# A change to a kernel

A Trainium2 kernel in raw Bass. Each change is traced through the code before it is run; then its result is given, and at the end why.

## The inputs

From the reference program:

~~~python
kernel_name = 'mk_gps_d1_gnn_r8_85a073'
~~~

The reference program's inputs, by name, type and shape:

~~~text
x: float32 [1250, 1024]
src: int32 [41250]
dst: int32 [41250]
L0_gnn_W: float32 [1024, 1024]
L0_gnn_b: float32 [1024]
L0_mix_Wq: float32 [1024, 1024]
L0_mix_bq: float32 [1024]
L0_mix_Wk: float32 [1024, 1024]
L0_mix_bk: float32 [1024]
L0_mix_Wv: float32 [1024, 1024]
L0_mix_bv: float32 [1024]
L0_mix_Wo: float32 [1024, 1024]
L0_mix_bo: float32 [1024]
L0_ffn_w1_w: float32 [512, 1024]
L0_ffn_w1_s: float32 [512]
L0_ffn_w2_w: float32 [512, 1024]
L0_ffn_w2_s: float32 [512]
L0_ffn_h1_w: float32 [512, 512]
L0_ffn_h1_s: float32 [512]
L0_ffn_h2_w: float32 [512, 512]
L0_ffn_h2_s: float32 [512]
L0_ffn_w3_w: float32 [1024, 512]
L0_ffn_w3_s: float32 [1024]
~~~

## The kernel

This version passes the check below. Parts that the changes do not touch are left out, as marked.

~~~python
from contextlib import ExitStack
import concourse.bass as bass
from concourse import mybir
F32 = mybir.dt.float32
F32R = mybir.dt.float32r
BF16 = mybir.dt.bfloat16
F16 = mybir.dt.float16
I32 = mybir.dt.int32
U16 = mybir.dt.uint16
I16 = mybir.dt.int16
ALU = mybir.AluOpType
ACT = mybir.ActivationFunctionType
AX = mybir.AxisListType
RMAX = bass.bass_isa.ReduceOp.max
P = 128
N = 1250
D = 1024
HID = 512
E = 41250
NT = -(-N // P)
KD = D // P
KH = HID // P
HALF = 512
NCH = -(-E // P)
ROWS_P, ROWS_T = 108, 3
NCH_PAD = 336
STATIC_CHUNKS = 6
EXTRA_CHUNKS = 2
EX_COL = 64
PAIRS = STATIC_CHUNKS // 2
OH_BUFS = 3
KEY_BUFS = 4
WIN = 16
WCOLS = WIN * NT
NWIN = NT * P // WIN
WPT = P // WIN
CHUNKS = [(0, 418), (418, 416), (834, 416)]
RING = 10
STAGE = 3
WO_BUFS = 4
PH_BUFS = 3
XR_BUFS = 3
EXACT_COUNT = 4096
LN_EPS = 1e-5
DEN_EPS = 1e-6
NEVER = 2000
BIG = 400.0
KV0, Q0, G0, M0, A0, B0, C0, D0, E0 = 0, 32, 48, 64, 72, 80, 88, 92, 96
NSLICE = 104
GATED = [(2 * s + f, c) for s in range(2) for c in range(3) for f in range(2)]
def rows(t):
    return min(P, N - t * P)
# ... lines 53 to 71 left out
UNIT = units()
NBANK = 3
SLAB_END = {KV0 + KD * s + KD - 1: UNIT["kv", s, NT - 1] for s in range(4)}
SLAB_END.update({Q0 + KD - 1: UNIT["q", 3, 2], Q0 + 2 * KD - 1: UNIT["q", 7, 2]})
SLAB_END.update({G0 + KD * (h + 1) - 1: UNIT["h", h, NT - 1] for h in range(2)})
SLAB_END.update({M0 + KD - 1: UNIT["mix", 0, NT - 1], A0 + KD - 1: UNIT["b", 1, 2], B0 + KD - 1: UNIT["b", 3, 2],
                 C0 + KH - 1: UNIT["g1", KH - 1, 2], D0 + KH - 1: UNIT["g2", KH - 1, 2]})
def windows_of(step):
    if 10 <= step < 40:
        g, j = divmod(step - 10, 3)
        return list(range(8 * g + 3 * j, 8 * g + min(3 * j + 3, 8)))
    return []
def sums_of(step):
    return step + 1 + (step + 1) // NT
def tile_ended(step):
    return [w // WPT for w in windows_of(step) if w % WPT == WPT - 1]
def build(nc, x, src_cols, dst_cols, dst_rows, wslices, wo, bkv, bq, gb, bo, scales, w3s, out):
    with ExitStack() as ctx:
        def sb(name, shape, dt, where=ctx):
            return where.enter_context(nc.sbuf_tensor(name, shape, dt))
        def sem(name):
            return ctx.enter_context(nc.semaphore(name))
        PS = ctx.enter_context(nc.psum_tensor("PS", [P, 8, 512], F32))
        act_t = sb("act_t", [P, 2, KD, N], F32R)
        ring = sb("ring", [P, RING, 2, 512], F32R)
        stage = sb("stage", [P, STAGE, 512], F32)
        ident = sb("ident", [P, P], F32)
        ones = sb("ones", [P, P], F32)
        st_blk = sb("st_blk", [P, KD, P], F32)
        dinv = sb("dinv", [P, NT], F32)
        deg = sb("deg", [P, 4, NT], F32)
        bq_sb = sb("bq_sb", [P, KD], F32)
        scl = sb("scl", [P, 4, KH], F32)
        stats = sb("stats", [P, 2, 12], F32)
        mv = sb("mv", [P, 2, 2], F32)
        ln = sb("ln", [P, 2, 6], F32)
        cmx = sb("cmx", [P, 16], F32)
        big_i = sb("big_i", [P, 1], I32)
        more_i = sb("more_i", [P, 1], I32)
# ... lines 111 to 174 left out
        phin_d = nc.dram_tensor("phin_d", [KD, P, N], F32, kind="Internal").ap()
        ct_d = nc.dram_tensor("ct_d", [NT, P, NT * P], U16, kind="Internal").ap()
        x1_d = nc.dram_tensor("x1_d", [N, D], F32, kind="Internal").ap()
        x2_d = nc.dram_tensor("x2_d", [N, D], F32, kind="Internal").ap()
        acc_full = sem("acc_full")
        acc_free = [sem(f"acc_free{b}") for b in range(NBANK)]
        stage_in = [sem(f"stage_in{i}") for i in range(STAGE)]
        w_hi = sem("w_hi")
        w_ready = sem("w_ready")
# ... lines 184 to 213 left out
        csum_ready = sem("csum_ready")
        deg_done = sem("deg_done")
        ct_stored = [sem(f"ct_stored{i}") for i in range(2)]
        ex_ready = sem("ex_ready")
# ... lines 218 to 225 left out
        phin_stored = [sem(f"phin_stored{i}") for i in range(2)]
        root_deg = sem("root_deg")
        deg_copied = sem("deg_copied")
        dinv_ready = sem("dinv_ready")
        cmx_ready = sem("cmx_ready")
        cmx_all = sem("cmx_all")
        big_ready = sem("big_ready")
# ... lines 233 to 259 left out
        def bank(i):
            return i % NBANK
        def wait_read(eng, i):
            eng.wait_ge(acc_free[bank(i)], i // NBANK + 1)
        def wait_full(eng, i):
            eng.wait_ge(acc_full, i + 1)
        def slice_ready(k):
            return k + 1 if k < M0 else k + 1 - KD
        def wait_released(eng, k):
            if k in SLAB_END:
                wait_full(eng, SLAB_END[k])
            else:
                eng.wait_ge(w_used, k + 1 - sum(e < k for e in SLAB_END))
        def slot(k):
            return k % RING
        def xrows(d, t):
            return d[t * P:t * P + rows(t), :]
        block = ctx.enter_context(nc.Block())
        @block.sync
        def _(sp):
            sp.dma_start(xrow[:, 0, :], xrows(x, 0)).then_inc(x_in[0], 16)
            sp.dma_start(xrow[:, 1, :], xrows(x, 1)).then_inc(x_in[1], 16)
            sp.dma_start(e_src[:], src_cols).then_inc(edges_in, 16)
            sp.dma_start(e_dst[:], dst_cols).then_inc(edges_in, 16)
            sp.dma_start(d_rows[0:ROWS_P], dst_rows).then_inc(edges_in, 16)
            for s in range(2):
                sp.dma_start(kvb[:, s, :], bkv[s:s + 1, :].to_broadcast([P, 512])).then_inc(kvb_in[s], 16)
            sp.dma_start(bq_sb[:], bq).then_inc(small_in, 16)
# ... lines 288 to 291 left out
            def kvb_load(s):
                sp.wait_ge(s_done, (NT + 1) * (s - 1))
                sp.dma_start(kvb[:, s % 2, :], bkv[s:s + 1, :].to_broadcast([P, 512])).then_inc(kvb_in[s % 2], 16)
            def phin_store(f):
                sp.wait_ge(phin_ready, 3 * (f + 1))
                sp.dma_start(phin_d[f], phiq[:, f % 2, :]).then_inc(phin_stored[f % 2], 16)
            def keys_load(dt):
                if dt == 0:
                    sp.wait_ge(bounds_ready, 1)
                    sp.wait_ge(keys_ready, 1)
                if dt >= KEY_BUFS:
                    sp.wait_ge(kcur_ready, dt - KEY_BUFS + 1)
                for j in range(WPT):
                    w = WPT * dt + j
                    first = sp.value_load(bounds[0:1, w:w + 1], min_val=0, max_val=NCH)
                    sp.dma_start(kraw[:, dt % KEY_BUFS, j], keys[:, bass.ds(first, STATIC_CHUNKS), :]).then_inc(keys_got[dt], 16)
            for dt in range(KEY_BUFS):
                keys_load(dt)
            for step in range(64):
                if step in (NT + 1, 2 * NT + 1):
                    kvb_load(step // NT + 1)
                for dt in (tile_ended(step - 1) if step >= 1 else []):
                    sp.wait_ge(ct_ready, dt + 1)
                    sp.dma_start(ct_d[dt], ctile[:, dt % 2].rearrange("p a b -> p (a b)")).then_inc(ct_stored[dt % 2], 16)
# ... lines 316 to 323 left out
            def ctu_load(i):
                if i >= 2:
                    sp.wait_ge(clo_ready, i - 1)
                sp.dma_start(ctu[:, i % 2].rearrange("p a b -> p (a b)"), ct_d[i % NT]).then_inc(ctu_in[i % 2], 16)
            def xh_load(i):
                half, t = divmod(i, NT)
                if i >= 2:
                    sp.wait_ge(x1_stored[i % 2], 16 * (i // 2))
                sp.dma_start(xh[0:rows(t), i % 2, :],
                             x[t * P:t * P + rows(t), half * 512:half * 512 + 512]).then_inc(xh_in[i % 2], 16)
            def gb_load(half):
                if half:
                    sp.wait_ge(x1_ready, NT)
                cols = slice(half * 512, half * 512 + 512)
                sp.dma_start(gb_sb[:, 0, :], gb[:, cols].to_broadcast([P, 512])).then_inc(gb_in, 16)
                sp.dma_start(gb_sb[:, 1, :], bo[:, cols].to_broadcast([P, 512])).then_inc(gb_in, 16)
            def wo_load(i):
                half, p = divmod(i, KD)
                if i >= WO_BUFS:
                    wait_full(sp, UNIT["m", (i - WO_BUFS) // KD, (i - WO_BUFS) % KD])
                sp.dma_start(wo_sb[:, i % WO_BUFS, :], wo[p, :, half * 512:half * 512 + 512]).then_inc(wo_in[i % WO_BUFS], 16)
            def ph_load(i):
                if i >= PH_BUFS:
                    sp.wait_ge(ph_lo, i - PH_BUFS + 1)
                f, c = divmod(i, 3)
                o, n = CHUNKS[c]
                sp.dma_start(ph_in[:, i % PH_BUFS, 0:n], phin_d[f, :, o:o + n]).then_inc(ph_loaded[i % PH_BUFS], 16)
# ... lines 351 to 407 left out
            def y_load(t):
                if t >= XR_BUFS:
                    sp.wait_ge(y_stored[t % XR_BUFS], 16 * (t // XR_BUFS))
                sp.dma_start(xr[0:rows(t), t % XR_BUFS, :], xrows(x2_d, t)).then_inc(y_in[t % XR_BUFS], 16)
# ... lines 412 to 418 left out
                sp.dma_start(xrows(out, t), xr[0:rows(t), t % XR_BUFS, :]).then_inc(y_stored[t % XR_BUFS], 16)
                if t + XR_BUFS < NT:
                    y_load(t + XR_BUFS)
            for b in range(XR_BUFS):
                sp.wait_ge(y_stored[b], 16 * len(range(b, NT, XR_BUFS)))
        @block.gpsimd
        def _(pool):
            chain = [0]
            def link(ins):
                chain[0] += 1
                ins.then_inc(pool_chain, 1)
                pool.wait_ge(pool_chain, chain[0])
            slices = list(range(M0)) + list(range(A0, NSLICE))
            def load(n):
                pool.dma_start(stage[:, n % STAGE, :], wslices[n]).then_inc(stage_in[n % STAGE], 16)
            for n in range(STAGE):
                load(n)
            link(nc.gpsimd.memset(ident[:], 0.0))
            nc.gpsimd.affine_select(out=ident[:], in_=ident[:], compare_op=ALU.not_equal, fill=1.0, base=0,
                                    pattern=[[-1, P]], channel_multiplier=1).then_inc(consts, 1)
            def split(n):
                k = slices[n]
                pool.wait_ge(stage_in[n % STAGE], 16 * (n // STAGE + 1))
                if k >= RING:
                    wait_released(pool, k - RING)
                nc.gpsimd.tensor_copy(ring[:, slot(k), 0, :], stage[:, n % STAGE, :]).then_inc(w_hi, 1)
                pool.wait_ge(w_hi, n + 1)
                nc.gpsimd.tensor_tensor(ring[:, slot(k), 1, :], stage[:, n % STAGE, :],
                                        ring[:, slot(k), 0, :].bitcast(F32), ALU.subtract).then_inc(w_ready, 1)
                if n + STAGE < len(slices):
                    pool.wait_ge(w_ready, n + 1)
                    load(n + STAGE)
            for n in range(8):
                split(n)
            nc.gpsimd.memset(ones[:], 1.0).then_inc(consts, 1)
            nc.gpsimd.memset(st_blk[:], 0.0).then_inc(consts, 1)
            nc.gpsimd.iota(iota_i[:], [[1, WCOLS]], base=0, channel_multiplier=0).then_inc(consts, 1)
            nc.gpsimd.iota(d_id[:, 0, :], [[1, ROWS_T]], base=1, channel_multiplier=ROWS_T,
                           allow_small_or_imprecise_dtypes=True).then_inc(consts, 1)
            nc.gpsimd.iota(d_id[:, 1, :], [[-1, ROWS_T]], base=int(BIG), channel_multiplier=-ROWS_T,
                           allow_small_or_imprecise_dtypes=True).then_inc(consts, 1)
            nc.gpsimd.iota(thr[:], [[WIN, NWIN]], base=0, channel_multiplier=0,
                           allow_small_or_imprecise_dtypes=True).then_inc(consts, 1)
            pool.wait_ge(score_ready, 1)
            nc.gpsimd.partition_all_reduce(sall[:], smax[:], P, RMAX).then_inc(bounds_max, 1)
            for n in range(8, 58):
                split(n)
            pool.wait_ge(cmx_ready, 1)
            nc.gpsimd.partition_all_reduce(cmx[:, 12:13], cmx[:, 11:12], P, RMAX).then_inc(cmx_all, 1)
            for n in range(58, len(slices)):
                split(n)
        @block.scalar
        def _(act):
            def ln_root(i):
                act.wait_ge(var_ready, i + 1)
                nc.scalar.activation(ln[0:rows(i % NT), i % 2, 1:2], ln[0:rows(i % NT), i % 2, 0:1],
                                     ACT.Sqrt).then_inc(std_ready, 1)
            def ln_apply(i):
                t = i % NT
                r = rows(t)
                act.wait_ge(rstd_ready, i + 1)
                if i >= 2:
                    act.wait_ge(tr_done, 2 * (i - 1))
                if i < NT:
                    to, of = xn[0:r, i % 2, :], xrow[0:r, i % 2, :]
                else:
                    to, of = xn2[0:r, i % 2, :], xr[0:r, i % XR_BUFS, :]
                nc.scalar.activation(to, of, ACT.Identity, bias=ln[0:r, i % 2, 5:6],
                                     scale=ln[0:r, i % 2, 4:5]).then_inc(xn_ready, 1)
            def transposed_hi(i):
                t = i % NT
                for g in range(2):
                    act.wait_ge(tr_done, 2 * i + g + 1)
                    nc.scalar.activation(
                        act_t[:, 0, 4 * g:4 * g + 4, t * P:t * P + rows(t)],
                        PS[:, 5 + g, :].rearrange("p (a b) -> p a b", a=4)[:, :, 0:rows(t)],
                        ACT.Copy).then_inc(tr_hi, 1)
            def adj_out(w):
                dt, j = divmod(w, WPT)
                act.wait_ge(adj_done, w + 1)
                if j == 0 and dt >= 2:
                    act.wait_ge(ct_stored[dt % 2], 16 * (dt // 2))
                    act.wait_ge(csum_ready, dt - 1)
                nc.scalar.activation(
                    ctile[:, dt % 2, :, j * WIN:(j + 1) * WIN],
                    PS[:, 5 + w % 2, 0:WCOLS].rearrange("p (a b) -> p b a", a=WIN),
                    ACT.Copy).then_inc(cnt_ready, 1)
            for i in range(2):
                ln_root(i)
                ln_apply(i)
            transposed_hi(0)
            for step in range(40):
                r = rows(step % NT)
                if step < 8:
                    ln_root(step + 2)
                    ln_apply(step + 2)
                if step < 9:
                    transposed_hi(step + 1)
                counted = windows_of(step - 1) if step else []
                for w in counted[:1]:
                    adj_out(w)
                act.wait_ge(kmin_ready, step + 1)
                nc.scalar.activation(kexp[0:r, step % 2, :], kmin[0:r, step % 2, :], ACT.Exp).then_inc(kexp_ready, 1)
                u = UNIT["kv", step // NT, step % NT]
                if step >= 2:
                    act.wait_ge(s_done, sums_of(step - 2))
                nc.scalar.activation(vt[0:r, step % 2, :], PS[0:r, bank(u), 256:512],
                                     ACT.Copy).then_inc(acc_free[bank(u)], 1)
                for w in counted[1:]:
                    adj_out(w)
            for w in windows_of(39):
                adj_out(w)
            act.wait_ge(s_done, sums_of(39))
            act.wait_ge(consts, 3)
            s_ps = PS[:, 3:5, :].rearrange("p a (b c) -> p (a b) c", c=P)
            for g in range(2):
                o = slice(64 * g, 64 * g + 64)
                nc.scalar.activation(st_blk[o, :, o], s_ps[o, :, o], ACT.Copy).then_inc(st_ready, 1)
            for i in range(2):
                u = UNIT["z", i]
                wait_full(act, u)
                act.wait_ge(z_cleared, 1)
                z_ps = PS[:, bank(u), :].rearrange("p (a b) -> p a b", a=4)
                nc.scalar.activation(zblk[0:64, 4 * i:4 * i + 4, 0:64], z_ps[0:64, :, 0:64], ACT.Copy)
                nc.scalar.activation(zblk[64:P, 4 * i:4 * i + 4, 64:P], z_ps[64:P, :, 64:P],
                                     ACT.Copy).then_inc(acc_free[bank(u)], 1)
            act.wait_ge(small_in, 32)
            for i in range(24):
                f, c = divmod(i, 3)
                n = CHUNKS[c][1]
                u = UNIT["q", f, c]
                act.wait_ge(qmin_ready, i + 1)
                if i >= 2:
                    act.wait_ge(phiq_ready, i - 1)
                nc.scalar.activation(qexp[:, i % 2, 0:n], qmin[:, i % 2, 0:n], ACT.Exp).then_inc(qact_ready, 1)
                nc.scalar.activation(qrel[:, i % 2, 0:n], PS[:, bank(u), 0:n], ACT.Relu,
                                     bias=bq_sb[:, f:f + 1]).then_inc(acc_free[bank(u)], 1)
                if i:
                    for w in windows_of(40 + i - 1):
                        adj_out(w)
            def h_out(half, t):
                u = UNIT["h", half, t]
                wait_full(act, u)
                if half:
                    wait_full(act, UNIT["agg", 0, NT - 1])
                nc.scalar.activation(hs[0:rows(t), 0, t, :], PS[0:rows(t), bank(u), :], ACT.Copy,
                                     scale=dinv[0:rows(t), t:t + 1]).then_inc(hs_hi, 1)
            def cf_out(i):
                act.wait_ge(ctu_in[i % 2], 16 * (i // 2 + 1))
                if i >= 2:
                    wait_full(act, UNIT["agg", (i - 2) // NT, (i - 2) % NT])
                nc.scalar.activation(cf[:, i % 2], ctu[:, i % 2], ACT.Copy).then_inc(cf_ready, 1)
            act.wait_ge(deg_copied, 1)
            nc.scalar.activation(deg[:, 1, :], deg[:, 0, :], ACT.Sqrt).then_inc(root_deg, 1)
            act.wait_ge(dinv_ready, 1)
            for b in range(2):
                act.wait_ge(ct_stored[b], 16 * NT // 2)
            for t in range(NT):
                h_out(0, t)
                if t in (6, 8):
                    cf_out((t - 6) // 2)
            for t in range(NT - 1):
                cf_out(t + 2)
            for t in range(NT):
                h_out(1, t)
                if t == 2:
                    cf_out(NT + 1)
            def m_out(half, p):
                u = UNIT["m", half, p]
                wait_full(act, u)
                to = m1[:, 0, p, :] if half else ring[:, slot(M0 + p), 0, :]
                nc.scalar.activation(to, PS[:, bank(u), :], ACT.Copy).then_inc(m_hi, 1)
            wait_full(act, UNIT["h", 1, NT - 1])
            for p in range(KD):
                m_out(0, p)
            def ph_split(i):
                f, c = divmod(i, 3)
                o, n = CHUNKS[c]
                act.wait_ge(ph_loaded[i % PH_BUFS], 16 * (i // PH_BUFS + 1))
                nc.scalar.activation(act_t[:, 0, f, o:o + n], ph_in[:, i % PH_BUFS, 0:n], ACT.Copy).then_inc(ph_hi, 1)
            for t in range(NT):
                for i in range(3 * t, min(3 * t + 3, 3 * KD)):
# ... lines 601 to 606 left out
            for t in range(NT):
                ln_root(NT + t)
                if t >= 1:
                    transposed_hi(NT + t - 1)
                ln_apply(NT + t)
            for i, (f, c) in enumerate(GATED):
                o, n = CHUNKS[c]
# ... lines 614 to 621 left out
                wait_read(act, UNIT["b", f, c])
                nc.scalar.activation(hid_t[:, 0, f, o:o + n], hb[:, i % 2, 0:n], ACT.Copy).then_inc(hid_hi, 1)
            for g in range(2):
                for i in range(12):
# ... lines 626 to 637 left out
                    to = hid_t if g else act_t
                    nc.scalar.activation(to[:, 0, f, o:o + n], hb[:, i % 2, 0:n], ACT.Copy).then_inc(g_hi, 1)
        @block.vector
        def _(dve):
            chain = [0]
            def link(ins):
                chain[0] += 1
                ins.then_inc(dve_chain, 1)
                dve.wait_ge(dve_chain, chain[0])
            def ln_stats(i):
                t = i % NT
                r = rows(t)
                src = xrow[0:r, i % 2, :] if i < NT else xr[0:r, i % XR_BUFS, :]
                for g in range(2):
                    link(dve.bn_stats(stats[0:r, i % 2, 6 * g:6 * g + 6], src[:, 512 * g:512 * g + 512]))
                link(dve.bn_aggr(mv[0:r, i % 2, :], stats[0:r, i % 2, :]))
                dve.tensor_scalar(ln[0:r, i % 2, 0:1], mv[0:r, i % 2, 1:2], LN_EPS, None,
                                  ALU.add).then_inc(var_ready, 1)
            def newton(v, root, y, tmp, tmp2, last):
                link(dve.reciprocal(y, root))
                link(dve.tensor_tensor(tmp, y, y, ALU.mult))
                link(dve.tensor_tensor(tmp2, tmp, v, ALU.mult))
                link(dve.tensor_scalar(tmp, tmp2, -0.5, 1.5, ALU.mult, ALU.add))
                return dve.tensor_tensor(last, y, tmp, ALU.mult)
            def ln_finish(i):
                r = rows(i % NT)
                c = [ln[0:r, i % 2, j:j + 1] for j in range(6)]
                dve.wait_ge(std_ready, i + 1)
                dve.wait_ge(var_ready, i + 1)
                link(newton(c[0], c[1], c[2], c[3], c[5], c[4]))
                dve.scalar_tensor_tensor(c[5], mv[0:r, i % 2, 0:1], -1.0, c[4], ALU.mult, ALU.mult).then_inc(rstd_ready, 1)
            def transposed_lo(i):
                t = i % NT
                for g in range(2):
                    dve.wait_ge(tr_hi, 2 * i + g + 1)
                    o = slice(t * P, t * P + rows(t))
                    dve.tensor_tensor(act_t[:, 1, 4 * g:4 * g + 4, o],
                                      PS[:, 5 + g, :].rearrange("p (a b) -> p a b", a=4)[:, :, 0:rows(t)],
                                      act_t[:, 0, 4 * g:4 * g + 4, o].bitcast(F32), ALU.subtract).then_inc(tr_lo, 1)
            def edge_list():
                dve.wait_ge(edges_in, 48)
# ... lines 679 to 695 left out
                for t in range(ROWS_T):
# ... lines 697 to 700 left out
                    link(dve.tensor_scalar(lo, lo, d_id[a, 1, t:t + 1], None, ALU.mult))
                dve.tensor_reduce(smax[a].rearrange("p (a b) -> p a b", a=2), score[a], AX.X, ALU.max).then_inc(score_ready, 1)
            def edge_bounds():
                dve.wait_ge(bounds_max, 1)
                link(dve.tensor_scalar(smax[:, 0:NWIN], sall[:, 0:NWIN], -1.0, BIG, ALU.mult, ALU.add))
                link(dve.tensor_scalar(smax[:, 0:NWIN], smax[:, 0:NWIN], float(NCH), None, ALU.min))
                link(dve.tensor_copy(bounds[:, 0:NWIN], smax[:, 0:NWIN]))
                link(dve.tensor_copy(bounds[:, NWIN:], sall[:, NWIN:]))
                link(dve.tensor_tensor(smax[:, 0:NWIN], sall[:, NWIN:], smax[:, 0:NWIN], ALU.subtract))
                link(dve.tensor_reduce(cmx[:, 14:15], smax[:, 0:NWIN], AX.X, ALU.max))
                dve.tensor_scalar(more_i[:], cmx[:, 14:15], 0.0, None, ALU.max).then_inc(bounds_ready, 1)
            def first_chunk(w):
                return dve.value_load(bounds[0:1, w:w + 1], min_val=0, max_val=NCH)
            def end_chunk(w):
                return dve.value_load(bounds[0:1, NWIN + w:NWIN + w + 1], min_val=0, max_val=NCH + 1)
            trips = dve.alloc_register("extra_trips")
            dve.reg_mov(trips, 0)
            def group_keys(dt):
                dve.wait_ge(keys_got[dt], 16 * WPT)
                dve.tensor_tensor(kcur[:, dt % 2], kraw[:, dt % KEY_BUFS].rearrange("p w c k -> p w k c"),
                                  key_off[:, WPT * dt:WPT * (dt + 1), :].unsqueeze(3).to_broadcast([P, WPT, 2, STATIC_CHUNKS]),
                                  ALU.add).then_inc(kcur_ready, 1)
                dve.wait_ge(kcur_ready, dt + 1)
# ... lines 724 to 730 left out
                def pairs(k, n):
                    return k.rearrange("p (a b) -> p a b", b=2).unsqueeze(2).to_broadcast([P, PAIRS, n, 2])
                def count(n):
                    return iota_2[:, 0:n, :].unsqueeze(1).to_broadcast([P, PAIRS, n, 2])
# ... lines 735 to 737 left out
            def extra_counts(dt, more):
                with dve.If(more > STATIC_CHUNKS):
                    for j in range(WPT):
# ... lines 741 to 744 left out
                        with dve.If(end > first + STATIC_CHUNKS):
                            with dve.Fori(first + STATIC_CHUNKS, end, EXTRA_CHUNKS) as c:
                                for k in range(EXTRA_CHUNKS):
                                    at = bass.ds(c + k, 1)
                                    dve.tensor_scalar(ex_src[:, k, :], iota_c[:, 0:P], keys[:, at, 0], None, ALU.is_equal)
                                    ins = dve.tensor_scalar(ex_dst[:, k, :], iota_c[:], keys[:, at, 1], float(-WCOLS * w),
                                                            ALU.subtract, ALU.is_equal)
                                ins.then_inc(ex_ready, 1)
                                dve.reg_add(trips, trips, 1)
# ... lines 754 to 757 left out
            def count_tile(dt, more):
                dve.wait_ge(cnt_ready, WPT * (dt + 1))
                extra_counts(dt, more)
                c = ctile[:, dt % 2, dt, :]
                dve.tensor_tensor(c, c, ident_u[:], ALU.add).then_inc(ct_ready, 1)
                dve.wait_ge(ct_ready, dt + 1)
                if dt >= 2:
                    dve.wait_ge(deg_done, dt - 1)
                link(dve.tensor_tensor(cadd[:, 0:5], ctile[:, dt % 2, 0:5], ctile[:, dt % 2, 5:10], ALU.add))
                link(dve.tensor_tensor(cadd[:, 5:7], cadd[:, 0:2], cadd[:, 2:4], ALU.add))
                link(dve.tensor_tensor(cadd[:, 7], cadd[:, 5], cadd[:, 6], ALU.add))
                dve.tensor_tensor(csum[:, dt % 2, :], cadd[:, 7], cadd[:, 4], ALU.add).then_inc(csum_ready, 1)
                dve.wait_ge(csum_ready, dt + 1)
                link(dve.tensor_reduce(cmx[:, dt:dt + 1], csum[:, dt % 2, :], AX.X, ALU.max))
            for i in range(2):
                dve.wait_ge(x_in[i % 2], 16)
# ... lines 774 to 778 left out
            for step in range(40):
# ... lines 780 to 797 left out
                if step == 10:
                    dve.wait_ge(bounds_ready, 1)
                    dve_more = dve.value_load(more_i[0:1, 0:1], min_val=0, max_val=NCH + 1)
                for w in windows_of(step)[:1]:
                    window(w)
                dve.wait_ge(kexp_ready, step + 1)
                if step >= 2:
                    dve.wait_ge(s_done, sums_of(step - 2))
                dve.scalar_tensor_tensor(phik[0:r, b, :], kb[0:r, b, :], 0.0, kexp[0:r, b, :],
                                         ALU.max, ALU.add).then_inc(phik_ready, 1)
                dve.wait_ge(phik_ready, step + 1)
                z = ksum[0:r, 256 * s:256 * s + 256]
                if t == 0:
                    dve.tensor_copy(z, phik[0:r, b, :]).then_inc(ksum_ready, 1)
                else:
                    dve.tensor_tensor(z, z, phik[0:r, b, :], ALU.add).then_inc(ksum_ready, 1)
                for w in windows_of(step)[1:]:
                    window(w)
                for dt in (tile_ended(step - 1) if step >= 1 else []):
                    count_tile(dt, dve_more)
                dve.wait_ge(ksum_ready, step + 1)
            for dt in tile_ended(39):
                count_tile(dt, dve_more)
            wait_full(dve, UNIT["z", 0])
            dve.memset(zblk[:], 0.0).then_inc(z_cleared, 1)
            dve.wait_ge(small_in, 32)
            def q_out(i):
                f, c = divmod(i, 3)
                o, n = CHUNKS[c]
                u = UNIT["q", f, c]
                wait_full(dve, u)
                dve.tensor_scalar(qmin[:, i % 2, 0:n], PS[:, bank(u), 0:n], bq_sb[:, f:f + 1], 0.0,
                                  ALU.add, ALU.min).then_inc(qmin_ready, 1)
                dve.wait_ge(qact_ready, i + 1)
                wait_read(dve, u)
                if f >= 2 and c == 0:
                    dve.wait_ge(phin_stored[f % 2], 16 * (f // 2))
                dve.tensor_tensor(phiq[:, f % 2, o:o + n], qexp[:, i % 2, 0:n], qrel[:, i % 2, 0:n],
                                  ALU.add).then_inc(phiq_ready, 1)
            def den_out(i):
                f, c = divmod(i, 3)
                o, n = CHUNKS[c]
                dve.wait_ge(den_done, i + 1)
                dve.tensor_scalar(rec[:, i % 2, 0:n], PS[:, 3 + i % 2, 0:n], DEN_EPS, None, ALU.add).then_inc(den_read, 1)
                dve.wait_ge(den_read, i + 1)
                link(dve.reciprocal(rec[:, i % 2, 0:n], rec[:, i % 2, 0:n]))
                dve.tensor_tensor(phiq[:, f % 2, o:o + n], phiq[:, f % 2, o:o + n], rec[:, i % 2, 0:n],
                                  ALU.mult).then_inc(phin_ready, 1)
            for i in range(24):
                q_out(i)
                if i >= 3:
                    den_out(i - 3)
            link(dve.tensor_reduce(cmx[:, 11:12], cmx[:, 0:NT], AX.X, ALU.max))
            dve.tensor_copy(cmx[:, 13:14], cmx[:, 11:12]).then_inc(cmx_ready, 1)
            link(dve.memset(deg[:], 1.0))
            dve.wait_ge(deg_done, NT)
            last = rows(NT - 1)
            link(dve.tensor_copy(deg[:, 0, 0:NT - 1], PS[:, 7, 0:NT - 1]))
            dve.tensor_copy(deg[0:last, 0, NT - 1:NT], PS[0:last, 7, NT - 1:NT]).then_inc(deg_copied, 1)
            dve.wait_ge(root_deg, 1)
            newton(deg[:, 0, :], deg[:, 1, :], deg[:, 2, :], deg[:, 3, :], deg[:, 1, :], dinv[:]).then_inc(dinv_ready, 1)
            dve.wait_ge(dinv_ready, 1)
            dve.wait_ge(cmx_all, 1)
            dve.tensor_copy(big_i[:], cmx[:, 12:13]).then_inc(big_ready, 1)
            def h_lo(half, t):
                r = rows(t)
                u = UNIT["h", half, t]
                dve.wait_ge(hs_hi, NT * half + t + 1)
                dve.scalar_tensor_tensor(hs[0:r, 1, t, :], PS[0:r, bank(u), :], dinv[0:r, t:t + 1],
                                         hs[0:r, 0, t, :].bitcast(F32), ALU.mult, ALU.subtract).then_inc(acc_free[bank(u)], 1)
            def c_lo(i):
                dve.wait_ge(cf_ready, i + 1)
                if i >= 1:
                    wait_full(dve, UNIT["agg", (i - 1) // NT, (i - 1) % NT])
                dve.tensor_tensor(clo[:], ctu[:, i % 2], cf[:, i % 2].bitcast(F32), ALU.subtract).then_inc(clo_ready, 1)
            def agg_out(i):
                half, t = divmod(i, NT)
# ... lines 875 to 879 left out
                a = xh[0:r, i % 2, :]
                dve.scalar_tensor_tensor(gt[0:r, :], PS[0:r, bank(u), :], dinv[0:r, t:t + 1], gb_sb[0:r, 0, :],
                                         ALU.mult, ALU.add).then_inc(acc_free[bank(u)], 1)
                wait_read(dve, u)
                link(dve.scalar_tensor_tensor(a, gt[0:r, :], 0.0, a, ALU.max, ALU.add))
                dve.tensor_tensor(a, a, gb_sb[0:r, 1, :], ALU.add).then_inc(x1_ready, 1)
            for t in range(NT):
# ... lines 887 to 895 left out
            def m_lo(half, p):
                u = UNIT["m", half, p]
                dve.wait_ge(m_hi, KD * half + p + 1)
                if half:
                    to, hi = m1[:, 1, p, :], m1[:, 0, p, :]
                else:
                    to, hi = ring[:, slot(M0 + p), 1, :], ring[:, slot(M0 + p), 0, :]
                dve.tensor_tensor(to, PS[:, bank(u), :], hi.bitcast(F32), ALU.subtract).then_inc(acc_free[bank(u)], 1)
            for p in range(KD):
                m_lo(0, p)
            for t in range(NT):
                for i in range(3 * t, min(3 * t + 3, 3 * KD)):
# ... lines 908 to 910 left out
                    dve.tensor_tensor(act_t[:, 1, f, o:o + n], ph_in[:, i % PH_BUFS, 0:n],
                                      act_t[:, 0, f, o:o + n].bitcast(F32), ALU.subtract).then_inc(ph_lo, 1)
                agg_out(NT + t)
                if t + 1 < NT:
                    c_lo(NT + t + 1)
            def mix_out(i):
                half, t = divmod(i, NT)
                r = rows(t)
                u = UNIT["mix", half, t]
                wait_full(dve, u)
                dve.wait_ge(xr_in[i], 32 if half else 16)
                a = xr[0:r, i % XR_BUFS, 512 * half:512 * half + 512]
                dve.tensor_tensor(a, PS[0:r, bank(u), :], a, ALU.add).then_inc(acc_free[bank(u)], 1)
                wait_read(dve, u)
# ... lines 925 to 937 left out
            for i, (f, c) in enumerate(GATED):
# ... lines 939 to 945 left out
                dve.tensor_tensor(hid_t[:, 1, f, o:o + n], hb[:, i % 2, 0:n], hid_t[:, 0, f, o:o + n].bitcast(F32),
                                  ALU.subtract).then_inc(hid_lo, 1)
            for j in range(24):
                g, i = divmod(j, 12)
# ... lines 950 to 954 left out
                dve.tensor_tensor(to[:, 1, f, o:o + n], hb[:, i % 2, 0:n], to[:, 0, f, o:o + n].bitcast(F32),
                                  ALU.subtract).then_inc(g_lo, 1)
            dve.wait_ge(w3s_in, 16)
            for t in range(NT):
# ... lines 959 to 969 left out
        def _(pe):
            def open_unit(u):
                if u >= NBANK:
                    pe.wait_ge(acc_free[bank(u)], u // NBANK)
                return bank(u)
# ... lines 975 to 987 left out
            def node_rows(hl, k, t):
                return act_t[:, hl, k, t * P:t * P + rows(t)]
            def gemm_rows(u, t, k0, first, last):
                b = open_unit(u)
                out_ap = PS[0:rows(t), b, :]
                for k in range(KD):
                    if first:
                        pe.wait_ge(w_ready, slice_ready(k0 + k))
                    pe.matmul(out_ap, node_rows(0, k, t), ring[:, slot(k0 + k), 0, :], start=(k == 0), stop=False)
                    pe.matmul(out_ap, node_rows(1, k, t), ring[:, slot(k0 + k), 0, :], start=False, stop=False)
                    ins = pe.matmul(out_ap, node_rows(0, k, t), ring[:, slot(k0 + k), 1, :], start=False, stop=(k == KD - 1))
                    if last and k < KD - 1:
                        ins.then_inc(w_used, 1)
                ins.then_inc(acc_full, 1)
# ... lines 1002 to 1023 left out
            def window(w):
                b = 5 + w % 2
                o = w % OH_BUFS
                pe.wait_ge(onehot, w + 1)
                if w >= 2:
                    pe.wait_ge(cnt_ready, w - 1)
                for j in range(STATIC_CHUNKS):
                    ins = pe.matmul(PS[:, b, 0:WCOLS], oh_src[:, o, j // 2, :, j % 2], oh_dst[:, o, j // 2, :, j % 2],
                                    start=(j == 0), stop=(j == STATIC_CHUNKS - 1))
                ins.then_inc(adj_done, 1)
            def extra_counts(dt, more):
                with pe.If(more > STATIC_CHUNKS):
                    for w in range(WPT * dt, WPT * (dt + 1)):
                        first = pe.value_load(bounds[0:1, w:w + 1], min_val=0, max_val=NCH)
                        end = pe.value_load(bounds[0:1, NWIN + w:NWIN + w + 1], min_val=0, max_val=NCH + 1)
                        with pe.If(end > first + STATIC_CHUNKS):
                            with pe.Fori(first + STATIC_CHUNKS, end, EXTRA_CHUNKS):
# ... lines 1041 to 1045 left out
                                ins.then_inc(ex_used, 1)
            def degree(dt, more):
                extra_counts(dt, more)
                pe.wait_ge(csum_ready, dt + 1)
                pe.matmul(PS[0:rows(dt), 7, dt:dt + 1], csum[:, dt % 2, 0:rows(dt)], ones[:, 0:1],
                          start=True, stop=True).then_inc(deg_done, 1)
            pe_more = None
            pe.wait_ge(consts, 1)
            transpose_tile(0)
            for step in range(40):
# ... lines 1056 to 1058 left out
                if step == 10:
                    pe.wait_ge(bounds_ready, 1)
                    pe_more = pe.value_load(more_i[0:1, 0:1], min_val=0, max_val=NCH + 1)
                if s == 0:
                    pe.wait_ge(tr_lo, 2 * (t + 1))
                gemm_rows(UNIT["kv", s, t], t, KV0 + KD * s, t == 0, t == NT - 1)
                counted = windows_of(step - 1) if step >= 1 else []
                for w in counted[:2]:
                    window(w)
                if step >= 1:
                    kv_sum(step - 1)
                for w in counted[2:]:
                    window(w)
                for dt in (tile_ended(step - 2) if step >= 2 else []):
                    degree(dt, pe_more)
            for w in windows_of(39):
                window(w)
            kv_sum(39)
            for dt in tile_ended(38):
                degree(dt, pe_more)
            pe.wait_ge(consts, 2)
            pe.wait_ge(ksum_ready, 40)
            for i in range(2):
                u = UNIT["z", i]
                b = open_unit(u)
                for j in range(4):
                    ins = pe.matmul(PS[:, b, P * j:P * (j + 1)], ksum[:, P * (4 * i + j):P * (4 * i + j + 1)], ones[:],
                                    start=True, stop=True)
                ins.then_inc(acc_full, 1)
            def gemm_cols(u, f, c, k0, nk, x_t, first, last):
                o, n = CHUNKS[c]
                b = open_unit(u)
                out_ap = PS[:, b, 0:n]
                for k in range(nk):
                    if first:
                        pe.wait_ge(w_ready, slice_ready(k0 + k))
                    w = [ring[:, slot(k0 + k), hl, f * P:(f + 1) * P] for hl in range(2)]
                    pe.matmul(out_ap, w[0], x_t[:, 0, k, o:o + n], start=(k == 0), stop=False)
                    pe.matmul(out_ap, w[0], x_t[:, 1, k, o:o + n], start=False, stop=False)
                    ins = pe.matmul(out_ap, w[1], x_t[:, 0, k, o:o + n], start=False, stop=(k == nk - 1))
                    if last and k < nk - 1:
                        ins.then_inc(w_used, 1)
                ins.then_inc(acc_full, 1)
            def denominator(i):
                f, c = divmod(i, 3)
                o, n = CHUNKS[c]
                for j in range(2):
                    wait_read(pe, UNIT["z", j])
                pe.wait_ge(st_ready, 2)
                pe.wait_ge(phiq_ready, i + 1)
                if i >= 2:
                    pe.wait_ge(den_read, i - 1)
                pe.matmul(PS[:, 3 + i % 2, 0:n], zblk[:, f, :], phiq[:, f % 2, o:o + n],
                          start=True, stop=True).then_inc(den_done, 1)
            for i in range(24):
                f, c = divmod(i, 3)
                gemm_cols(UNIT["q", f, c], f % 4, c, Q0 + KD * (f // 4), KD, act_t, f % 4 == 0 and c == 0,
                          f % 4 == 3 and c == 2)
                if i >= 3:
                    denominator(i - 3)
                if i == 0:
                    for dt in tile_ended(39):
                        degree(dt, pe_more)
            pe_big = None
            for half in range(2):
                for t in range(NT):
                    u = UNIT["h", half, t]
                    gemm_rows(u, t, G0 + KD * half, t == 0, t == NT - 1)
                    if half == 0 and t < 3:
                        denominator(21 + t)
                if half:
                    for p in range(KD):
                        u = UNIT["m", 0, p]
                        b = open_unit(u)
                        pe.wait_ge(st_ready, 2)
# ... lines 1134 to 1161 left out
            def mix(half, t):
                u = UNIT["mix", half, t]
                b = open_unit(u)
                out_ap = PS[0:rows(t), b, :]
                for k in range(KD):
                    m = [m1[:, hl, k, :] if half else ring[:, slot(M0 + k), hl, :] for hl in range(2)]
                    pe.matmul(out_ap, node_rows(0, k, t), m[0], start=(k == 0), stop=False)
                    pe.matmul(out_ap, node_rows(1, k, t), m[0], start=False, stop=False)
                    ins = pe.matmul(out_ap, node_rows(0, k, t), m[1], start=False, stop=(k == KD - 1))
                    if half == 0 and t == NT - 1 and k < KD - 1:
                        ins.then_inc(w_used, 1)
                ins.then_inc(acc_full, 1)
# ... lines 1174 to 1191 left out
            for i, (f, c) in enumerate(GATED):
                k0 = A0 if f < 2 else B0
                o, n = CHUNKS[c]
                pe.wait_ge(tr_lo, 2 * NT + 2 * (-(-(o + n) // P)))
# ... lines 1196 to 1209 left out
            for t in range(NT):
                for h in range(2):
# ... lines 1212 to 1214 left out
                    for k in range(KH):
                        s = slot(E0 + KH * h + k)
                        if t == 0:
                            pe.wait_ge(w_ready, slice_ready(E0 + KH * h + k))
                        lhs = [hid_t[:, hl, k, t * P:t * P + rows(t)] for hl in range(2)]
                        pe.matmul(out_ap, lhs[0], ring[:, s, 0, :], start=(k == 0), stop=False)
# ... lines 1221 to 1223 left out
_OUT = ((N, D), "float32")
def kernel(**inputs):
# ... lines 1226 to 1258 left out
    for name, v in a.items():
        v = np.ascontiguousarray(v)
        arrays[f"in_{name}_dram"] = v
        args.append(nc.dram_tensor(f"in_{name}_dram", v.shape, mybir.dt.from_np(v.dtype), kind="ExternalInput").ap())
    args.append(nc.dram_tensor("out_0_dram", _OUT[0], F32, kind="ExternalOutput").ap())
# ... lines 1264 to 1267 left out
~~~

## The check

Each version is built for the chip and then run in the instruction-level simulator with its race detector on. The run must end, and the outputs must be finite and agree with the reference within bounds. A version can fail by a data race, a semaphore race, a deadlock, NaN or inf, wrong values, a read of memory that it has not written, or a refusal by the build. The simulator fills memory that was never written with NaN and refuses most reads of bytes that still belong to an earlier tile.

## Change 1, to the kernel above

~~~diff
--- before.py
+++ after.py
@@ -36,7 +36,10 @@
 WPT = P // WIN
 CHUNKS = [(0, 418), (418, 416), (834, 416)]
 RING = 10
-STAGE = 3
+STAGE = 4
+HI_ACT = 64
+LO_POOL = 10
+LO_DVE = 40
 WO_BUFS = 4
 PH_BUFS = 3
 XR_BUFS = 3
@@ -272,6 +275,20 @@
                 eng.wait_ge(w_used, k + 1 - sum(e < k for e in SLAB_END))
         def slot(k):
             return k % RING
+        slices = list(range(M0)) + list(range(A0, NSLICE))
+        def weight_hi(eng, copy, n):
+            k = slices[n]
+            eng.wait_ge(stage_in[n % STAGE], 16 * (n // STAGE + 1))
+            if k >= RING:
+                wait_released(eng, k - RING)
+            copy(ring[:, slot(k), 0, :], stage[:, n % STAGE, :]).then_inc(w_hi, 1)
+        def weight_lo(eng, n):
+            k = slices[n]
+            eng.wait_ge(w_hi, n + 1)
+            if n:
+                eng.wait_ge(w_ready, n)
+            eng.tensor_tensor(ring[:, slot(k), 1, :], stage[:, n % STAGE, :],
+                              ring[:, slot(k), 0, :].bitcast(F32), ALU.subtract).then_inc(w_ready, 1)
         def xrows(d, t):
             return d[t * P:t * P + rows(t), :]
         block = ctx.enter_context(nc.Block())
@@ -428,7 +445,6 @@
                 chain[0] += 1
                 ins.then_inc(pool_chain, 1)
                 pool.wait_ge(pool_chain, chain[0])
-            slices = list(range(M0)) + list(range(A0, NSLICE))
             def load(n):
                 pool.dma_start(stage[:, n % STAGE, :], wslices[n]).then_inc(stage_in[n % STAGE], 16)
             for n in range(STAGE):
@@ -436,20 +452,16 @@
             link(nc.gpsimd.memset(ident[:], 0.0))
             nc.gpsimd.affine_select(out=ident[:], in_=ident[:], compare_op=ALU.not_equal, fill=1.0, base=0,
                                     pattern=[[-1, P]], channel_multiplier=1).then_inc(consts, 1)
-            def split(n):
-                k = slices[n]
-                pool.wait_ge(stage_in[n % STAGE], 16 * (n // STAGE + 1))
-                if k >= RING:
-                    wait_released(pool, k - RING)
-                nc.gpsimd.tensor_copy(ring[:, slot(k), 0, :], stage[:, n % STAGE, :]).then_inc(w_hi, 1)
-                pool.wait_ge(w_hi, n + 1)
-                nc.gpsimd.tensor_tensor(ring[:, slot(k), 1, :], stage[:, n % STAGE, :],
-                                        ring[:, slot(k), 0, :].bitcast(F32), ALU.subtract).then_inc(w_ready, 1)
+            def weights(n):
+                if n >= HI_ACT:
+                    weight_hi(pool, nc.gpsimd.tensor_copy, n)
+                if n < LO_POOL or n >= LO_DVE:
+                    weight_lo(nc.gpsimd, n)
                 if n + STAGE < len(slices):
                     pool.wait_ge(w_ready, n + 1)
                     load(n + STAGE)
             for n in range(8):
-                split(n)
+                weights(n)
             nc.gpsimd.memset(ones[:], 1.0).then_inc(consts, 1)
             nc.gpsimd.memset(st_blk[:], 0.0).then_inc(consts, 1)
             nc.gpsimd.iota(iota_i[:], [[1, WCOLS]], base=0, channel_multiplier=0).then_inc(consts, 1)
@@ -461,12 +473,12 @@
                            allow_small_or_imprecise_dtypes=True).then_inc(consts, 1)
             pool.wait_ge(score_ready, 1)
             nc.gpsimd.partition_all_reduce(sall[:], smax[:], P, RMAX).then_inc(bounds_max, 1)
-            for n in range(8, 58):
-                split(n)
+            for n in range(8, 42):
+                weights(n)
             pool.wait_ge(cmx_ready, 1)
             nc.gpsimd.partition_all_reduce(cmx[:, 12:13], cmx[:, 11:12], P, RMAX).then_inc(cmx_all, 1)
-            for n in range(58, len(slices)):
-                split(n)
+            for n in range(42, len(slices)):
+                weights(n)
         @block.scalar
         def _(act):
             def ln_root(i):
@@ -503,10 +515,20 @@
                     ctile[:, dt % 2, :, j * WIN:(j + 1) * WIN],
                     PS[:, 5 + w % 2, 0:WCOLS].rearrange("p (a b) -> p b a", a=WIN),
                     ACT.Copy).then_inc(cnt_ready, 1)
-            for i in range(2):
-                ln_root(i)
-                ln_apply(i)
+            def hi(n):
+                weight_hi(act, lambda o, i: nc.scalar.activation(o, i, ACT.Copy), n)
+            ln_root(0)
+            hi(0)
+            hi(1)
+            ln_apply(0)
+            hi(2)
+            hi(3)
             transposed_hi(0)
+            for n in range(4, 10):
+                hi(n)
+                if n == 6:
+                    ln_root(1)
+                    ln_apply(1)
             for step in range(40):
                 r = rows(step % NT)
                 if step < 8:
@@ -514,6 +536,9 @@
                     ln_apply(step + 2)
                 if step < 9:
                     transposed_hi(step + 1)
+                if step % NT == NT - 1:
+                    for n in range(step // NT * KD + 10, step // NT * KD + 16):
+                        hi(n)
                 counted = windows_of(step - 1) if step else []
                 for w in counted[:1]:
                     adj_out(w)
@@ -526,6 +551,9 @@
                                      ACT.Copy).then_inc(acc_free[bank(u)], 1)
                 for w in counted[1:]:
                     adj_out(w)
+                if step % NT == NT - 1:
+                    for n in range(step // NT * KD + 16, step // NT * KD + 18):
+                        hi(n)
             for w in windows_of(39):
                 adj_out(w)
             act.wait_ge(s_done, sums_of(39))
@@ -547,15 +575,18 @@
                 f, c = divmod(i, 3)
                 n = CHUNKS[c][1]
                 u = UNIT["q", f, c]
+                if i % 12 == 11:
+                    for n in range(42 + 8 * (i // 12), 48 + 8 * (i // 12)):
+                        hi(n)
                 act.wait_ge(qmin_ready, i + 1)
                 if i >= 2:
                     act.wait_ge(phiq_ready, i - 1)
                 nc.scalar.activation(qexp[:, i % 2, 0:n], qmin[:, i % 2, 0:n], ACT.Exp).then_inc(qact_ready, 1)
                 nc.scalar.activation(qrel[:, i % 2, 0:n], PS[:, bank(u), 0:n], ACT.Relu,
                                      bias=bq_sb[:, f:f + 1]).then_inc(acc_free[bank(u)], 1)
-                if i:
-                    for w in windows_of(40 + i - 1):
-                        adj_out(w)
+                if i % 12 == 11:
+                    for n in range(48 + 8 * (i // 12), 50 + 8 * (i // 12)):
+                        hi(n)
             def h_out(half, t):
                 u = UNIT["h", half, t]
                 wait_full(act, u)
@@ -574,6 +605,9 @@
             for b in range(2):
                 act.wait_ge(ct_stored[b], 16 * NT // 2)
             for t in range(NT):
+                if t == NT - 1:
+                    for n in range(58, HI_ACT):
+                        hi(n)
                 h_out(0, t)
                 if t in (6, 8):
                     cf_out((t - 6) // 2)
@@ -816,6 +850,14 @@
                 for dt in (tile_ended(step - 1) if step >= 1 else []):
                     count_tile(dt, dve_more)
                 dve.wait_ge(ksum_ready, step + 1)
+                if t == NT - 2:
+                    for n in range(8 * s + 10, 8 * s + 16):
+                        if n < LO_DVE:
+                            weight_lo(dve, n)
+                if t == NT - 1:
+                    for n in range(8 * s + 16, 8 * s + 18):
+                        if n < LO_DVE:
+                            weight_lo(dve, n)
             for dt in tile_ended(39):
                 count_tile(dt, dve_more)
             wait_full(dve, UNIT["z", 0])
~~~

### Trace

1. Hunks in diff order.
 - Constants: `STAGE` 3 to 4 (`stage`, the `stage_in` list, slot `n % STAGE`); new `HI_ACT = 64`, `LO_POOL = 10`, `LO_DVE = 40`.
 - `slices`, `weight_hi`, `weight_lo` become shared helpers. They touch `ring`, `stage`, `stage_in`, `w_hi`, `w_ready`, `w_used`, `acc_full`.
 - Pool: `split` becomes `weights`, with hi only for n >= 64 and lo only for n < 10 or n >= 40. The `cmx_ready` wait moves from before n = 58 to before n = 42.
 - Scalar: the prologue is reordered with hi(0..9). hi(10..41) sits at steps 9, 19, 29, 39; hi(42..57) at i = 11 and 23; hi(58..63) before `h_out(0, 9)`. The `windows_of(40 + i - 1)` loop is removed.
 - Vector: `weight_lo` for n = 10..39 at t = 8 and t = 9 of each s.

2. Coverage. `slices` holds k = 0..63 for n = 0..63, then k = 72..103 for n = 64..95.
 - Scalar hi: 0..9, then 8s+10..8s+17 for s = 0..3, giving 10..41. Then 42..49 at i = 11, 50..57 at i = 23, and 58..63. All 64 appear once, in order.
 - Vector lo: 10..17, 18..25, 26..33, 34..39 (40 and 41 are cut by `if n < LO_DVE`).
 - Pool lo: 0..9 and 40..95. No slice is missing or doubled.

3. Can `w_hi` or `w_ready` be raised by two engines in either order? `weight_lo` has `eng.wait_ge(w_ready, n)` before raising it to n+1, so handovers at n = 10 and n = 40 are ordered. For `w_hi`, Pool's first increment is at n = 64. Pool has already run lo(63), which waits `w_hi >= 64`, so all Scalar increments precede it. The wait `w_ready >= n` closes the first, the lo(63) wait the second.

4. Is a stage slot overwritten early? `load(n + STAGE)` follows `pool.wait_ge(w_ready, n + 1)`. lo(n) waits for hi(n), so both reads of slot n % 4 are finished. Example: load(14) writes slot 2 after w_ready 11, which means lo(10) is complete. The ring's lo half is written only after hi waited in `wait_released`, and lo waits on that hi. Both writes are ordered after PE's release.

5. Operands. Scalar Copy from SBUF F32 into F32R has the same form as the `ph_split` copy. Vector's subtract takes two SBUF inputs starting at partition 0, so the different-quadrant hazard does not arise. The stage growth is 512 × 4 = 2048 bytes per partition; the full total cannot be formed because allocations are left out.

6. Scalar prologue. Does hi(0) or `transposed_hi(0)` wait on later work?
 - hi(0..3) need loads 0..3, issued first by Pool.
 - hi(4) needs load(4), after w_ready 1, after hi(0). hi(9) needs load(9), from weights(5). Pool reaches `score_ready` only after weights(7), so it does not block these.
 - `transposed_hi(0)` needs `tr_done` from tile 0. `transpose_tile` and the first Vector lines are left out; the printed lines show no need for `ln_root(1)` there.

7. Steps 8 and 9.
 - Vector at the end of step 8 runs lo(10..15) and waits `w_hi` 11.
 - Scalar at the start of step 9 runs hi(10), releasing k = 0 by `w_used >= 1`, which PE raises in `gemm_rows` of step 9 (t = NT-1).
 - That gemm waits `tr_lo` 20. Scalar's `transposed_hi(9)` is in step 8; the matching Vector call is in left-out lines.
 - load(12) and load(13) need lo(8) and lo(9) on Pool after `score_ready`; load(14) needs lo(10) on Vector, which needs only hi(10).
 - Then lo(16), lo(17) at the end of Vector step 9 wait hi(16), hi(17) at the end of Scalar step 9. They need `w_used` 7 and the full of unit kv 0,9.
 - PE step 10 needs w_ready up to 16, which lo(15) gave. The printed part makes no cycle.

8. A middle group, steps 18 and 19. Vector waits at the end of step 18 for hi(18..23). Scalar finishes step 18, including adj_out(19..21), without Vector step 19. PE gemm 19 releases k = 8..13. In step 19 Vector's `count_tile(2)` waits cnt_ready 24, raised by adj_out(23), which Scalar issues before hi(24). No cycle shows in the printed lines.

9. The removed loop: `windows_of` returns an empty list outside 10 <= step < 40, and 40 + i - 1 is at least 40. Nothing was lost.

10. Pool's moved wait. Does anything behind it feed `cmx_ready`? Pool now runs `for n in range(8, 42): weights(n)`, then `pool.wait_ge(cmx_ready, 1)`, then `for n in range(42, len(slices))`. At that point Pool has completed lo(40), lo(41) and issued loads up to 45. w_ready stands at 42 and can go no further, because lo(42) belongs to Pool (`n >= LO_DVE`).

11. Who raises `cmx_ready`? Vector: `dve.tensor_copy(cmx[:, 13:14], cmx[:, 11:12]).then_inc(cmx_ready, 1)`, printed after the whole `for i in range(24)` loop of `q_out`. The diff does not move it. So all 24 q units must be full first.

12. What do those units need? PE calls `gemm_cols(UNIT["q", f, c], f % 4, c, Q0 + KD * (f // 4), ...)`.
 - For i = 0..11 f is 0..3, slices 32..39, needing w_ready 40, which Vector supplied at lo(39).
 - For i = 12 f = 4, c = 0, k0 = 40 and `first` is true. It waits `w_ready >= slice_ready(40 + k) = 41 + k`, so 41 and 42 pass and k = 2 waits for 43.
 - 43 comes only from lo(42), behind Pool's wait.

13. Could another engine supply slice 42's lo half? Vector's last lo is 39 and Scalar does only hi. Scalar's hi(42..45) at i = 11 can run once PE's i = 11 gemm releases 32..35, but hi(46) waits load(46), which is issued in `weights(42)` on Pool. Scalar is therefore also held in front of its i = 11 `qmin_ready` wait. Vector stops in `q_out(11)` at `dve.wait_ge(qact_ready, i + 1)`, already one unit short of q 4,0.

14. Was the old place safe? Before the change Pool ran split(8..57) ahead of the wait, covering slices 40..47, so all q gemms could finish. For n = 57, k - RING = 47 waits the last q unit, which does not need `cmx_ready`. The new boundary of 42 cuts inside the second Q slab.

15. Forecast. The cycle is closed on every schedule: Pool waits for `cmx_ready`; Vector needs Scalar's i = 11 result and later q units; Scalar needs load(46) and PE needs lo(42), both behind Pool's wait. The handovers of `w_hi`, `w_ready`, `stage` and `ring` that come earlier are ordered by their waits, so no race is expected first. The run should stop in the q phase as a deadlock.

Verdict before the run: it deadlocks (chance of passing: 3 in 100).

### Result

The version deadlocked.

~~~text
DeadlockException: Deadlock detected!
simulate(): machine quiescent with 43 timeline(s) still parked — deadlock:
  core 0 I-10362: parked on SemWait { wait: SyncWait { sync_type: semaphore, id: 159, ant_name: Some("qact_ready"), wait_mode: sem_ge_imm, wait_value: Some(12), wait_reg: None }, receive_overhead_ns: 11 }
  core 0 I-1394: parked on SemWait { wait: SyncWait { sync_type: semaphore, id: 163, ant_name: Some("phin_ready"), wait_mode: sem_ge_imm, wait_value: Some(9), wait_reg: None }, receive_overhead_ns: 0 }
  core 0 I-16772: parked on SemWait { wait: SyncWait { sync_type: semaphore, id: 109, ant_name: Some("w_ready"), wait_mode: sem_ge_imm, wait_value: Some(43), wait_reg: None }, receive_overhead_ns: 29 }
~~~

## Trying a fix

Steps 10 to 13 found this fault. `w_ready` 43 is PE's wait for slice 42, `qact_ready` 12 is Vector in `q_out(11)`, and `phin_ready` 9 is `phin_store(2)`. The message lists three of 43 timelines. Pool must finish through `weights(57)` before waiting for `cmx_ready`.

~~~diff
--- before.py
+++ after.py
@@ -474,9 +474,9 @@
             pool.wait_ge(score_ready, 1)
             nc.gpsimd.partition_all_reduce(sall[:], smax[:], P, RMAX).then_inc(bounds_max, 1)
-            for n in range(8, 42):
+            for n in range(8, 58):
                 weights(n)
             pool.wait_ge(cmx_ready, 1)
             nc.gpsimd.partition_all_reduce(cmx[:, 12:13], cmx[:, 11:12], P, RMAX).then_inc(cmx_all, 1)
-            for n in range(42, len(slices)):
+            for n in range(58, len(slices)):
                 weights(n)
         @block.scalar
~~~

Loads 46 to 55 and lo halves 42 to 47 now precede the `cmx_ready` wait, so Scalar's groups at i = 11 and 23 and every q gemm can finish. lo(57) needs hi(57), which needs only the last q unit. Slice 58 must stay behind the wait, since Vector needs `cmx_all` before `h_lo`. No space or count changes. The main risk is a hidden fault around hi(58..63) or in left-out lines. Chance of passing: 88 in 100.

The patched version passed the check.

The run confirms that with the wait behind `weights(57)` the kernel finishes and the patched version passes; it was not run on a chip. The patch cures the fault and gives up only the early place of the wait. "Pool must finish through `weights(57)`" is too strong: `weights(51)`, which issues load(55), suffices by the printed lines. Nor does hi(57) need "only the last q unit": `weight_hi` also waits for `stage_in`, hence load(57).

## Why change 1 failed

The rule is in the code: a wait must not stand ahead of work that its own producer needs, directly or through a third engine. Before the change Pool did both halves of every slice itself, and its loop up to `split(57)` stood ahead of the `cmx_ready` wait, so nothing that the q phase needs was behind it. Each engine issues these instructions in program order, so a chip would hang too (not run).

The trace in hindsight. The forecast was right, and by the real cause. Steps 10 to 13 decided it, and they hold: Pool's moved wait, Vector's later increment, PE's need for lo(42), and Scalar's need for load(46).

Step 7 says that lo(10) needs only hi(10); `weight_lo` also waits for `w_ready` 10, which Pool's lo(9) raises, and this changes nothing in the outcome.

Steps 6 to 8 rested partly on left-out lines (`transpose_tile`, Vector's early steps). The first run already got through the k/v phase, since PE reached slice 42 and Vector `q_out(11)`. The trace named no second fault, and the patched version, which keeps the rest of the change, showed none.

To carry over. When a wait is moved earlier in an engine's stream, list the work now behind it (here the lo halves of slices 42 to 57 and the loads from 46 on) and check whether the instruction that raises the semaphore needs any of it, directly or through a third engine.
